# A change to a kernel

A Trainium2 kernel in Tile for eight cores. Each change is traced through the code before it is run; then its result is given, and at the end why.

## The inputs

From the reference program:

~~~python
kernel_name = 'mk_adj_preln_d2_adj_512_a17071'
~~~

The reference program's inputs, by name, type and shape, before any split over the cores:

~~~text
x: bfloat16 [32, 512, 512]
adj: bfloat16 [512, 512]
L0_gnn_Wq: bfloat16 [512, 512]
L0_gnn_bq: bfloat16 [512]
L0_gnn_Wk: bfloat16 [512, 512]
L0_gnn_bk: bfloat16 [512]
L0_gnn_Wv: bfloat16 [512, 512]
L0_gnn_bv: bfloat16 [512]
L1_gnn_weight: bfloat16 [512, 512]
L1_gnn_bias: bfloat16 [512]
~~~

## The kernel

This version passes the check below.

~~~python
from concourse import mybir
import concourse.bass as bass
from concourse import replica_groups as rg
from concourse.masks import make_identity
ACT = mybir.ActivationFunctionType
ALU = mybir.AluOpType
F32 = mybir.dt.float32
BF16 = mybir.dt.bfloat16
NB = 4
T = 4
D = 512
H = 8
HD = 64
VW = HD + 1
EPS = 1e-5
def input_shard_spec():
    return {"x": (("core_a", "core_b", "hbm"), None, None)}
def kernel(tc, ins, outs):
    nc = tc.nc
    out = outs[0]
    x = ins["x"]
    from contextlib import ExitStack
    with ExitStack() as st:
        const = st.enter_context(tc.tile_pool(name="const", bufs=1))
        work = st.enter_context(tc.tile_pool(name="work", bufs=2))
        small = st.enter_context(tc.tile_pool(name="small", bufs=4))
        psS = st.enter_context(tc.tile_pool(name="psS", bufs=2, space=bass.MemoryType.PSUM))
        psV = st.enter_context(tc.tile_pool(name="psV", bufs=1, space=bass.MemoryType.PSUM))
        psG = st.enter_context(tc.tile_pool(name="psG", bufs=3, space=bass.MemoryType.PSUM))
        xs = [const.tile([128, T, D], BF16, name=f"x{b}") for b in range(NB)]
        xv = [x[b].rearrange("(p i) d -> p i d", p=128) for b in range(NB)]
        wq = const.tile([128, 4, D], BF16, name="wq")
        wk = const.tile([128, 4, D], BF16, name="wk")
        wv = const.tile([128, 4, D], BF16, name="wv")
        wl = const.tile([128, 4, D], BF16, name="wl")
        adj = const.tile([128, T, D], BF16, name="adj")
        bqk = const.tile([128, 2, 4], BF16, name="bqk")
        bv = const.tile([128, D], BF16, name="bv")
        bl = const.tile([128, D], BF16, name="bl")
        wview = lambda k: ins[k].rearrange("(c p) o -> p c o", p=128)
        for i in range(T):
            eng = nc.sync if i % 2 == 0 else nc.scalar
            eng.dma_start(out=xs[0][:, i, :], in_=xv[0][:, i, :])
        nc.sync.dma_start(out=wq[:], in_=wview("L0_gnn_Wq"))
        nc.scalar.dma_start(out=wk[:], in_=wview("L0_gnn_Wk"))
        with nc.allow_non_contiguous_dma("per-partition biases"):
            nc.sync.dma_start(out=bqk[:, 0, :], in_=ins["L0_gnn_bq"].rearrange("(c p) -> p c", p=128))
            nc.sync.dma_start(out=bqk[:, 1, :], in_=ins["L0_gnn_bk"].rearrange("(c p) -> p c", p=128))
        nc.sync.dma_start(out=adj[:], in_=ins["adj"].rearrange("(p i) m -> p i m", p=128))
        nc.sync.dma_start(out=wv[:], in_=wview("L0_gnn_Wv"))
        nc.sync.dma_start(out=bv[:], in_=ins["L0_gnn_bv"][:].partition_broadcast(128))
        nc.sync.dma_start(out=xs[1][:], in_=xv[1])
        nc.sync.dma_start(out=wl[:], in_=wview("L1_gnn_weight"))
        nc.sync.dma_start(out=bl[:], in_=ins["L1_gnn_bias"][:].partition_broadcast(128))
        nc.sync.dma_start(out=xs[2][:], in_=xv[2])
        nc.sync.dma_start(out=xs[3][:], in_=xv[3])
        ident = const.tile([128, 128], BF16, name="ident")
        make_identity(nc, ident[:])
        mhalf = const.tile([128, 4], F32, name="mhalf")
        nc.gpsimd.memset(mhalf[:], -0.5)
        vaug = [const.tile([128, T, H, VW], BF16, name=f"vaug{k}") for k in range(2)]
        for k in range(2):
            nc.gpsimd.memset(vaug[k][:, :, :, HD:VW], 1.0)
        adjT = const.tile([128, T, D], BF16, name="adjT")
        maskT = const.tile([128, T, D], BF16, name="maskT")
        dis = const.tile([128, T], F32, name="dis")
        rcp_all = const.tile([128, NB, T, H], F32, name="rcp_all")
        def stats(src, i, mv):
            st6 = small.tile([128, 6], F32, name="st6", bufs=8)
            nc.vector.bn_stats(st6[:], src[:, i, :])
            nc.vector.bn_aggr(mv[:, i, :], st6[:])
        def rsqrt(mv, rstd, sl):
            ve = small.tile([128, T], F32, name="ve")
            n = sl.stop - sl.start
            nc.vector.tensor_scalar(ve[:, 0:n], mv[:, sl, 1], EPS, None, op0=ALU.add)
            nc.gpsimd.tensor_tensor(rstd[:, sl], ve[:, 0:n], mhalf[:, 0:n], op=ALU.pow)
        hTs, QTs, KTs, x2s = {}, {}, {}, {}
        xns, ln1s = {}, {}
        def ln1_stats(b, i):
            if i == 0:
                ln1s[b] = (small.tile([128, T, 2], F32, name="mv1"), small.tile([128, T], F32, name="rstd1"))
                xns[b] = work.tile([128, T, D], BF16, name="xn")
            stats(xs[b], i, ln1s[b][0])
        def ln1_rsqrt(b, i0, i1):
            rsqrt(*ln1s[b], slice(i0, i1))
        def ln1_apply(b, i):
            mv, rstd = ln1s[b]
            nc.vector.tensor_scalar(xns[b][:, i, :], xs[b][:, i, :], mv[:, i, 0:1], rstd[:, i:i + 1],
                                    op0=ALU.subtract, op1=ALU.mult)
        def transp(b, half):
            if half == 0:
                hTs[b] = work.tile([128, 4, D], BF16, name="hT")
            ps = psG.tile([128, 2, D], BF16, name="psg")
            for c in range(2):
                for i in range(T):
                    dt = 2 * half + c
                    nc.tensor.transpose(ps[:, c, i * 128:(i + 1) * 128], xns[b][:, i, dt * 128:(dt + 1) * 128], ident[:])
            nc.scalar.activation(hTs[b][:, 2 * half:2 * half + 2, :], ps[:], ACT.Relu)
        def proj_qk(b, p, which):
            dst = QTs if which == 0 else KTs
            if p == 0:
                dst[b] = work.tile([128, 4, D], BF16, name="QT" if which == 0 else "KT")
            w = wq if which == 0 else wk
            ps = psG.tile([128, D], F32, name="psg")
            for c in range(4):
                nc.tensor.matmul(ps[:], w[:, c, p * 128:(p + 1) * 128], hTs[b][:, c, :], start=c == 0, stop=c == 3)
            if which == 0 or p % 2 == 0:
                nc.scalar.activation(dst[b][:, p, :], ps[:], ACT.Identity, bias=bqk[:, which, p:p + 1])
            else:
                nc.vector.tensor_scalar(dst[b][:, p, :], ps[:], bqk[:, 1, p:p + 1], None, op0=ALU.add)
        def proj_v(b, j):
            ps = psG.tile([128, D], F32, name="psg")
            for c in range(4):
                nc.tensor.matmul(ps[:], hTs[b][:, c, j * 128:(j + 1) * 128], wv[:, c, :], start=c == 0, stop=c == 3)
            nc.scalar.copy(vaug[b % 2][:, j, :, 0:HD], ps[:].rearrange("p (h d) -> p h d", h=H))
        ws = {}
        def scores(b, p, g):
            if g == 0:
                ws[b, p] = work.tile([128, T, 2, D], BF16, name="w")
            w = ws[b, p]
            tiles = []
            for jj in range(2):
                j = 2 * g + jj
                ps = psS.tile([128, 2, D], F32, name="pss")
                for hh in range(2):
                    r = slice(64 * hh, 64 * hh + 64)
                    nc.tensor.matmul(ps[:, hh, :], KTs[b][r, p, j * 128:(j + 1) * 128], QTs[b][r, p, :], start=True, stop=True)
                tiles.append((j, ps))
            for j, ps in tiles:
                nc.scalar.activation(w[:, j, :, :], ps[:], ACT.Exp, scale=0.125)
                nc.vector.tensor_tensor(w[:, j, :, :], w[:, j, :, :],
                                        maskT[:, j, :].unsqueeze(1).to_broadcast([128, 2, D]), op=ALU.mult)
        def attend(b, p, half):
            if p == 0 and half == 0:
                x2s[b] = work.tile([128, T, D], BF16, name="x2", bufs=3)
            w = ws[b, p]
            ps = psV.tile([128, 2, 2, VW], F32, name="psv")
            for ii in range(2):
                i = 2 * half + ii
                for hh in range(2):
                    for j in range(T):
                        nc.tensor.matmul(ps[:, ii, hh, :], w[:, j, hh, i * 128:(i + 1) * 128],
                                         vaug[b % 2][:, j, 2 * p + hh, :], start=j == 0, stop=j == T - 1)
            rc = rcp_all[:, b, 2 * half:2 * half + 2, 2 * p:2 * p + 2]
            nc.vector.reciprocal(rc, ps[:, :, :, HD])
            o = x2s[b][:, 2 * half:2 * half + 2, p * 128:(p + 1) * 128].rearrange("p i (h d) -> p i h d", h=2)
            nc.vector.tensor_tensor(o, ps[:, :, :, 0:HD], rc.unsqueeze(3).to_broadcast([128, 2, 2, HD]), op=ALU.mult)
        xb1s, h2s, aTs = {}, {}, {}
        def resid1(b):
            xb1 = work.tile([128, T, D], BF16, name="xb1")
            nc.vector.tensor_tensor(xb1[:], xs[b][:], bv[:].unsqueeze(1).to_broadcast([128, T, D]), op=ALU.add)
            xb1s[b] = xb1
        ln2s = {}
        def ln2_stats(b, i):
            if i == 0:
                ln2s[b] = (small.tile([128, T, 2], F32, name="mv2"), small.tile([128, T], F32, name="rstd2"),
                           small.tile([128, T], F32, name="nmr"))
                h2s[b] = work.tile([128, T, D], BF16, name="h2")
            x2 = x2s[b]
            nc.vector.tensor_tensor(x2[:, i, :], x2[:, i, :], xb1s[b][:, i, :], op=ALU.add)
            stats(x2, i, ln2s[b][0])
        def ln2_rsqrt(b, i0, i1):
            rsqrt(ln2s[b][0], ln2s[b][1], slice(i0, i1))
        def ln2_apply(b, i0, i1):
            mv, rstd, nmr = ln2s[b]
            sl = slice(i0, i1)
            nc.vector.scalar_tensor_tensor(nmr[:, sl], mv[:, sl, 0], -1.0, rstd[:, sl], op0=ALU.mult, op1=ALU.mult)
            for i in range(i0, i1):
                nc.scalar.activation(h2s[b][:, i, :], x2s[b][:, i, :], ACT.Relu, bias=nmr[:, i:i + 1], scale=rstd[:, i:i + 1])
        def ln2_bias(b):
            nc.vector.tensor_tensor(x2s[b][:], x2s[b][:], bl[:].unsqueeze(1).to_broadcast([128, T, D]), op=ALU.add)
        def agg(b, c):
            if c == 0:
                aTs[b] = work.tile([128, 4, D], BF16, name="aT")
            ps = psG.tile([128, D], F32, name="psg")
            for m in range(T):
                nc.tensor.matmul(ps[:], h2s[b][:, m, c * 128:(c + 1) * 128], adjT[:, m, :], start=m == 0, stop=m == T - 1)
            nc.scalar.copy(aTs[b][:, c, :], ps[:])
        def agg_cols(b, i):
            if i == 0:
                aTs[b] = work.tile([128, 4, D], BF16, name="aT")
            ps = psG.tile([128, 4, 128], F32, name="psg")
            for c in range(4):
                for m in range(T):
                    nc.tensor.matmul(ps[:, c, :], h2s[b][:, m, c * 128:(c + 1) * 128], adjT[:, m, i * 128:(i + 1) * 128],
                                     start=m == 0, stop=m == T - 1)
            nc.scalar.copy(aTs[b][:, :, i * 128:(i + 1) * 128], ps[:])
        outs_sb = {}
        def outp(b, i):
            if i == 0:
                outs_sb[b] = work.tile([128, T, D], BF16, name="osb", bufs=2)
            ps = psG.tile([128, D], F32, name="psg")
            for c in range(4):
                nc.tensor.matmul(ps[:], aTs[b][:, c, i * 128:(i + 1) * 128], wl[:, c, :], start=c == 0, stop=c == 3)
            nc.vector.scalar_tensor_tensor(outs_sb[b][:, i, :], ps[:], dis[:, i:i + 1], x2s[b][:, i, :],
                                           op0=ALU.mult, op1=ALU.add)
        ov = out.rearrange("(r b) (p i) d -> b p r i d", r=8, p=128)
        recv_pool = st.enter_context(tc.tile_pool(name="recv", bufs=1))
        dram_pool = st.enter_context(tc.tile_pool(name="recvd", bufs=1, space=bass.MemoryType.DRAM))
        last = recv_pool.tile([128, 7, T, D], BF16, name="last")
        early = [dram_pool.tile([7, 128, T * D], BF16, name=f"early{b}") for b in range(NB - 1)]
        CH = 4
        cc = st.enter_context(tc.collective(replica_groups=[list(range(8))], sems=NB - 1 + CH,
                                            shared_outs=[last[:]] + [e[:] for e in early]))
        def send(b, piece=None):
            osb = outs_sb[b]
            if piece is None:
                sl = slice(0, T)
                sem = cc.sems[b]
            else:
                sl = slice(piece * T // CH, (piece + 1) * T // CH)
                sem = cc.sems[NB - 1 + piece]
            nc.sync.dma_start(out=ov[b][:, 0, sl, :], in_=osb[:, sl, :])
            for arm in tc.SwitchCoreId([mybir.EngineType.Pool, mybir.EngineType.SP], n=128):
                base = arm.logical - arm.logical % 8
                phys = [rg.logical_to_physical_core_id(base + r, arm.node_id_4) for r in range(8)]
                r = arm.logical % 8
                if r:
                    to = rg.CoreAddress.from_physical(phys[0])
                    mask = rg.get_dma_mask_from_physical(phys[r], phys[0])
                    if piece is None:
                        dst = early[b][r - 1]
                        src = osb[:].rearrange("p i d -> p (i d)")
                    else:
                        dst, src = last[:, r - 1, sl, :], osb[:, sl, :]
                    cc.remote_dma(dst, src, remote_sem=sem, pid=to.pnc, routing_id=to.rid, dma_engine_mask=mask)
                else:
                    total = sum(bin(rg.get_dma_mask_from_physical(phys[q], phys[0])).count("1") for q in range(1, 8))
                    got = early[b][:] if piece is None else last[:]
                    if b == 0:
                        cc.wait_entry_barrier(synchronizes=[got])
                    cc.wait_inc(sem, total, acquire=[got])
                    if piece is None:
                        dst = out.rearrange("(r b) (p i) d -> b r p (i d)", r=8, p=128)[b][1:8]
                        nc.sync.dma_start(out=dst, in_=got)
                    else:
                        nc.sync.dma_start(out=ov[b][:, 1:8, sl, :], in_=last[:, :, sl, :])
        deg = small.tile([128, T], F32, name="deg")
        pos = small.tile([128, T], F32, name="pos")
        def adj_transp(half):
            ps = psG.tile([128, 2, D], BF16, name="psg")
            cols = adj[:].rearrange("p i (q j) -> p i q j", j=T)
            for c in range(2):
                j = 2 * half + c
                for i in range(T):
                    nc.tensor.transpose(ps[:, c, i * 128:(i + 1) * 128], cols[:, i, :, j], ident[:])
            sl = slice(2 * half, 2 * half + 2)
            nc.scalar.copy(adjT[:, sl, :], ps[:])
            nc.vector.tensor_scalar(maskT[:, sl, :], adjT[:, sl, :], 0.0, None, op0=ALU.not_equal)
        def degrees():
            nc.vector.tensor_reduce(deg[:], adj[:], axis=mybir.AxisListType.X, op=ALU.add)
            nc.vector.tensor_scalar(pos[:], deg[:], 0.0, None, op0=ALU.is_gt)
            nc.vector.tensor_scalar(deg[:], deg[:], 1e-30, None, op0=ALU.max)
            nc.gpsimd.tensor_tensor(dis[:], deg[:], mhalf[:], op=ALU.pow)
        def adj_scale():
            nc.vector.tensor_tensor(dis[:], dis[:], pos[:], op=ALU.mult)
            for j in range(T):
                nc.vector.tensor_scalar(adjT[:, j, :], adjT[:, j, :], dis[:, j:j + 1], None, op0=ALU.mult)
        def p_pieces(b):
            qk = lambda p: [lambda: proj_qk(b, p, 0), lambda: proj_qk(b, p, 1)]
            r = [lambda: transp(b, 0), lambda: transp(b, 1)] + qk(0)
            r += [lambda j=j: proj_v(b, j) for j in range(T)]
            return r + qk(1) + qk(2) + qk(3)
        def l_pieces(b):
            r = [lambda c=c: agg(b, c) for c in range(4)]
            return r + [lambda i=i: outp(b, i) for i in range(3)] + [lambda: (outp(b, 3), send(b))]
        def v_pieces(b):
            v = {s: [] for s in range(8)}
            if b == 0:
                v[0] += [lambda i=i: ln1_stats(1, i) for i in range(2)]
                v[1] += [lambda i=i: ln1_stats(1, i) for i in range(2, T)] + [lambda: ln1_rsqrt(1, 0, T)]
                v[2] += [degrees]
                v[3] += [lambda i=i: ln1_apply(1, i) for i in range(T)]
                v[4] += [adj_scale]
            else:
                v[0] += [lambda i=i: ln2_stats(b - 1, i) for i in range(T)] + [lambda: ln2_rsqrt(b - 1, 0, T)]
                v[1] += [lambda: ln2_apply(b - 1, 0, T)]
                v[2] += [lambda: ln2_bias(b - 1)]
            if b + 2 < NB:
                for i in range(T):
                    v[3 + i] += [lambda i=i: ln1_stats(b + 2, i)]
                v[6] += [lambda: ln1_rsqrt(b + 2, 0, T)]
                v[7] += [lambda i=i: ln1_apply(b + 2, i) for i in range(T)]
            v[5] += [lambda: resid1(b)]
            return v
        ET = mybir.EngineType
        with tc.manual_schedule(engines={ET.PE, ET.DVE, ET.Activation, ET.Pool, ET.SP}):
            for i in range(3):
                ln1_stats(0, i)
                ln1_rsqrt(0, i, i + 1)
            ln1_apply(0, 0)
            ln1_stats(0, 3)
            ln1_rsqrt(0, 3, 4)
            for i in range(1, T):
                ln1_apply(0, i)
            first = p_pieces(0)
            for f in first[:4]:
                f()
            adj_transp(0)
            adj_transp(1)
            for b in range(NB):
                P = p_pieces(b + 1) if b + 1 < NB else []
                L = l_pieces(b - 1) if b > 0 else []
                late = []
                if b == 0:
                    own = first[4:]
                    plan = [own[0:2], own[2:6], own[6:8], own[8:10], P[0:4], P[4:7], P[7:10], P[10:14]]
                elif b < NB - 1:
                    plan = [P[0:3], P[3:6], P[6:8] + L[0:1], L[1:4], L[4:7], L[7:8] + P[8:10], P[10:12], P[12:14]]
                else:
                    late = L[6:8]
                    plan = [[], [], L[0:1], L[1:2], L[2:3], L[3:4], L[4:5], L[5:6]]
                V = v_pieces(b)
                for s in range(8):
                    p, g = s // 2, s % 2
                    scores(b, p, g)
                    for f in plan[s][:2]:
                        f()
                    if s >= 2:
                        attend(b, (s - 2) // 2, s % 2)
                    for f in plan[s][2:]:
                        f()
                    for f in V[s]:
                        f()
                if b < NB - 1:
                    for half in range(2):
                        attend(b, 3, half)
            for half in range(2):
                b = NB - 1
                attend(b, 3, half)
                for i in range(2 * half, 2 * half + 2):
                    ln2_stats(b, i)
                ln2_rsqrt(b, 2 * half, 2 * half + 2)
            for f in late:
                f()
            for half in range(2):
                ln2_apply(b, 2 * half, 2 * half + 2)
            ln2_bias(b)
            agg_cols(b, 0)
            for i in range(1, T):
                agg_cols(b, i)
                outp(b, i - 1)
                send(b, i - 1)
            outp(b, T - 1)
            send(b, T - 1)
~~~

## The check

Each version is built for the chip and then run in the instruction-level simulator with its race detector on. The run must end, and the outputs must be finite and agree with the reference within bounds. A version can fail by a data race, a semaphore race, a deadlock, NaN or inf, wrong values, a read of memory that it has not written, or a refusal by the build. The simulator fills memory that was never written with NaN and refuses most reads of bytes that still belong to an earlier tile. Tile gives a tile its slot at its first write; tiles of one tag take their slots in the order in which the code first writes them, while other ready work may be reordered; a deadlock over slots is found when the kernel is built.

## Change 1, to the kernel above

~~~diff
--- before.py
+++ after.py
@@ -128,6 +128,9 @@
                 tiles.append((j, ps))
             for j, ps in tiles:
                 nc.scalar.activation(w[:, j, :, :], ps[:], ACT.Exp, scale=0.125)
+        def masks(b, p, g):
+            w = ws[b, p]
+            for j in range(2 * g, 2 * g + 2):
                 nc.vector.tensor_tensor(w[:, j, :, :], w[:, j, :, :],
                                         maskT[:, j, :].unsqueeze(1).to_broadcast([128, 2, D]), op=ALU.mult)
         def attend(b, p, half):
@@ -148,7 +151,7 @@
         xb1s, h2s, aTs = {}, {}, {}
         def resid1(b):
             xb1 = work.tile([128, T, D], BF16, name="xb1")
-            nc.vector.tensor_tensor(xb1[:], xs[b][:], bv[:].unsqueeze(1).to_broadcast([128, T, D]), op=ALU.add)
+            nc.gpsimd.tensor_tensor(xb1[:], xs[b][:], bv[:].unsqueeze(1).to_broadcast([128, T, D]), op=ALU.add)
             xb1s[b] = xb1
         ln2s = {}
         def ln2_stats(b, i):
@@ -168,7 +171,7 @@
             for i in range(i0, i1):
                 nc.scalar.activation(h2s[b][:, i, :], x2s[b][:, i, :], ACT.Relu, bias=nmr[:, i:i + 1], scale=rstd[:, i:i + 1])
         def ln2_bias(b):
-            nc.vector.tensor_tensor(x2s[b][:], x2s[b][:], bl[:].unsqueeze(1).to_broadcast([128, T, D]), op=ALU.add)
+            nc.gpsimd.tensor_tensor(x2s[b][:], x2s[b][:], bl[:].unsqueeze(1).to_broadcast([128, T, D]), op=ALU.add)
         def agg(b, c):
             if c == 0:
                 aTs[b] = work.tile([128, 4, D], BF16, name="aT")
@@ -258,9 +261,11 @@
                 nc.vector.tensor_scalar(adjT[:, j, :], adjT[:, j, :], dis[:, j:j + 1], None, op0=ALU.mult)
         def p_pieces(b):
             qk = lambda p: [lambda: proj_qk(b, p, 0), lambda: proj_qk(b, p, 1)]
-            r = [lambda: transp(b, 0), lambda: transp(b, 1)] + qk(0)
-            r += [lambda j=j: proj_v(b, j) for j in range(T)]
-            return r + qk(1) + qk(2) + qk(3)
+            tr = [lambda: transp(b, 0), lambda: transp(b, 1)]
+            v = [lambda j=j: proj_v(b, j) for j in range(T)]
+            if b == 0:
+                return tr + qk(0) + v + qk(1) + qk(2) + qk(3)
+            return tr + qk(0) + qk(1) + v + qk(2) + qk(3)
         def l_pieces(b):
             r = [lambda c=c: agg(b, c) for c in range(4)]
             return r + [lambda i=i: outp(b, i) for i in range(3)] + [lambda: (outp(b, 3), send(b))]
@@ -269,18 +274,19 @@
             if b == 0:
                 v[0] += [lambda i=i: ln1_stats(1, i) for i in range(2)]
                 v[1] += [lambda i=i: ln1_stats(1, i) for i in range(2, T)] + [lambda: ln1_rsqrt(1, 0, T)]
-                v[2] += [degrees]
-                v[3] += [lambda i=i: ln1_apply(1, i) for i in range(T)]
-                v[4] += [adj_scale]
+                v[2] += [lambda i=i: ln1_apply(1, i) for i in range(T)]
+                v[3] += [degrees]
+                v[6] += [adj_scale]
             else:
-                v[0] += [lambda i=i: ln2_stats(b - 1, i) for i in range(T)] + [lambda: ln2_rsqrt(b - 1, 0, T)]
-                v[1] += [lambda: ln2_apply(b - 1, 0, T)]
-                v[2] += [lambda: ln2_bias(b - 1)]
+                v[1] += [lambda i=i: ln2_stats(b - 1, i) for i in range(2)] + [lambda: ln2_rsqrt(b - 1, 0, 2)]
+                v[2] += [lambda i=i: ln2_stats(b - 1, i) for i in range(2, T)] + [lambda: ln2_rsqrt(b - 1, 2, T)]
+                v[2] += [lambda: ln2_apply(b - 1, 0, 2)]
+                v[3] += [lambda: ln2_apply(b - 1, 2, T), lambda: ln2_bias(b - 1)]
             if b + 2 < NB:
-                for i in range(T):
-                    v[3 + i] += [lambda i=i: ln1_stats(b + 2, i)]
-                v[6] += [lambda: ln1_rsqrt(b + 2, 0, T)]
-                v[7] += [lambda i=i: ln1_apply(b + 2, i) for i in range(T)]
+                v[4] += [lambda i=i: ln1_stats(b + 2, i) for i in range(2)]
+                v[5] += [lambda i=i: ln1_stats(b + 2, i) for i in range(2, T)] + [lambda: ln1_rsqrt(b + 2, 0, T)]
+                v[6] += [lambda i=i: ln1_apply(b + 2, i) for i in range(2)]
+                v[7] += [lambda i=i: ln1_apply(b + 2, i) for i in range(2, T)]
             v[5] += [lambda: resid1(b)]
             return v
         ET = mybir.EngineType
@@ -298,41 +304,41 @@
                 f()
             adj_transp(0)
             adj_transp(1)
+            lag = []
             for b in range(NB):
                 P = p_pieces(b + 1) if b + 1 < NB else []
                 L = l_pieces(b - 1) if b > 0 else []
                 late = []
                 if b == 0:
-                    own = first[4:]
-                    plan = [own[0:2], own[2:6], own[6:8], own[8:10], P[0:4], P[4:7], P[7:10], P[10:14]]
+                    q = first[4:] + P
+                    plan = [q[3 * s:3 * s + 3] for s in range(8)]
                 elif b < NB - 1:
-                    plan = [P[0:3], P[3:6], P[6:8] + L[0:1], L[1:4], L[4:7], L[7:8] + P[8:10], P[10:12], P[12:14]]
+                    plan = [P[0:3], P[3:6], P[6:9], P[9:12], P[12:13] + L[0:2], P[13:14] + L[2:4], L[4:6], L[6:8]]
                 else:
-                    late = L[6:8]
-                    plan = [[], [], L[0:1], L[1:2], L[2:3], L[3:4], L[4:5], L[5:6]]
+                    plan = [[], [], [], L[0:1], L[1:3], L[3:5], L[5:6], L[6:7]]
+                    late = L[7:8]
                 V = v_pieces(b)
                 for s in range(8):
                     p, g = s // 2, s % 2
                     scores(b, p, g)
                     for f in plan[s][:2]:
                         f()
-                    if s >= 2:
-                        attend(b, (s - 2) // 2, s % 2)
+                    for f in V[s]:
+                        f()
+                    masks(b, p, g)
                     for f in plan[s][2:]:
                         f()
-                    for f in V[s]:
-                        f()
-                if b < NB - 1:
-                    for half in range(2):
-                        attend(b, 3, half)
+                    lag.append((b, p, g))
+                    if len(lag) > 2:
+                        attend(*lag.pop(0))
+            for f in late:
+                f()
             for half in range(2):
                 b = NB - 1
                 attend(b, 3, half)
                 for i in range(2 * half, 2 * half + 2):
                     ln2_stats(b, i)
                 ln2_rsqrt(b, 2 * half, 2 * half + 2)
-            for f in late:
-                f()
             for half in range(2):
                 ln2_apply(b, 2 * half, 2 * half + 2)
             ln2_bias(b)
~~~

### Trace

1. Hunks in the diff's order.
 - `scores` keeps the matmuls and Exp; the mask multiply moves to a new `masks(b, p, g)`, in place on `ws[b, p]` (tag `w`, 2 slots) with `maskT`.
 - `resid1` moves to `nc.gpsimd`: `xb1`, `xs`, `bv`.
 - `ln2_bias` moves to `nc.gpsimd`: `x2s`, `bl`.
 - `p_pieces` puts `qk(1)` before `v` for b > 0.
 - `v_pieces` moves ln1, `degrees`, `adj_scale`, and splits ln2 in halves over steps 1 to 3 (`mv2`, `rstd2`, `nmr`, `h2`, `x2`).
 - The main loop has new plans, V before `masks`, a `lag` list that drives `attend` across batches, and `late` moved before the tail.

2. Masks. Is w attended before it is masked? Step s runs `scores(b, p, g)`, then `plan[s][:2]`, V[s], `masks(b, p, g)`, `plan[s][2:]`, and then perhaps `attend`. The attend of (p, 0) reads all four j of w. `if len(lag) > 2` makes it run at step 2p+2, after masks g=0 (step 2p) and g=1 (step 2p+1). j runs 0,1 for g=0 and 2,3 for g=1, the rows that Exp wrote. `maskT` is written by the two `adj_transp` calls before the loop. The multiply is DVE on SBUF bf16, as before.

3. Lag. Global step 2 pops step 0. Batch 0 thus leaves (0,3,0) and (0,3,1), popped at steps 0 and 1 of b=1. After b=3, s=7 the list still holds (3,3,0) and (3,3,1); nothing pops them, and the tail's `attend(b, 3, half)` does those two. Each attend runs once.

4. Do the w slots deadlock under the manual order? Pair n is first written at global step 2n, and its last attend is at 2n+3. Pair n+2 takes the same slot at step 2n+4, later on every queue. At b=1: (0,3) ends at step 1 and (1,1) takes its slot at step 2. No cycle arises.

5. vaug across batches. The attends of (b-1, 3) now read `vaug[(b-1) % 2]` at steps 0 and 1 of batch b, while `proj_v(b+1, ...)` writes the same buffer. For b=1, P is tr 0-1, qk0 2-3, qk1 4-5, v 6-9; `plan[2]` is P[6:9], so the first proj_v stands at step 2, after both attends. Tile tracks that write-after-read. For b=0, q holds 10 + 14 = 24 pieces, 3 per step: v0..v2 at s=0 and v3 at s=1, both before the first attend at the end of s=2.

6. Projections before scores, b=0: qk1 at s=1 (needed s=2), qk2 at s=2 (needed s=4), qk3 finishes as q[9] at s=3 (needed s=6). P[0], P[1] at s=3 transpose `xns[1]`, written by `ln1_apply(1, i)` in V[2]. P ends at s=7, so batch 1 finds all its QT and KT. For b=1 and b=2, P[0] needs `xns[b+1]`, whose `ln1_apply` calls stood at V[6] and V[7] of batch b-1. Each reads statistics from V[4], V[5] and rstd from V[5]. These orders hold.

7. GPSIMD operands. `xb1`, `xs`, `bv`, `x2s`, `bl` are all SBUF; the Trainium skill's GPSIMD page bars only PSUM there. `resid1(b)` at V[5] precedes `ln2_stats(b, ...)` at V[1] of b+1, or in the tail for b=3. `ln2_bias(b-1)` in V[3] follows both `ln2_apply` halves; the `outp` calls that read it come later, on other engines, with Tile's waits. Each core touches only its own partitions in these elementwise ops.

8. degrees and adj_scale: `dis` is written at V[3] and scaled at V[6] of b=0; `adjT` is first used by agg at b=1, s=4. Closed by those positions.

9. ln2 halves. attend(b-1,3,0) ends step 0 and writes i=0,1 of x2 for the last head pair; V[1] runs stats on i=0,1. attend(b-1,3,1) ends step 1; V[2] runs stats on i=2,3, then `ln2_apply(b - 1, 0, 2)`. V[3] runs `ln2_apply(b - 1, 2, T)`. So h2 rows m=0,1 exist after V[2] and rows m=2,3 only after V[3]. The consumer is `agg(b-1, c)`, which loops `for m in range(T)` over `h2s[b][:, m, ...]` and needs all four.

10. Where does agg first stand? For b=1 and b=2: `P[12:13] + L[0:2]` is plan[4]; its first two pieces run before V[4] but after V[3]. All four rows are present.

11. For b=3: `plan = [[], [], [], L[0:1], L[1:3], ...]`. At s=3 the list has one entry, `agg(2, 0)`, and `for f in plan[s][:2]` takes it. The line after it is `for f in V[s]`, which runs `ln2_apply(2, 2, T)`. So the code order is agg(2,0), then the ACT writes `h2s[2][:, 2, :]` and `h2s[2][:, 3, :]`.

12. Can anything make the reader wait? Dependencies follow accesses already recorded in code order; at agg(2,0) the tile `h2s[2]` has been written in rows 0 and 1 only. The later ln2_apply is a write after that read, so it waits for the matmuls, not the reverse. The engines are listed in `manual_schedule`, which fixes each engine's own order, and that wait holds the ACT writes behind the PE matmuls, so no reorder puts it first. Rows 2 and 3 of the slot last held `h2s[0]` (tag h2, 2 slots: batches 0, 2). The matmuls with m=2 and m=3 therefore read bytes never written as this tile, still the earlier tile's.

13. Was this safe before? The old code put ln2_apply whole in V[1], and L[0:1] in plan[2]; the old order kept the write first. The split to V[3] together with L[0:1] in plan[3] inverts it.

14. Remaining places. x2 tag, 3 slots: x2[3] is first written at b=3, s=2; the last reader of x2[0] is outp(0,3) at b=1, s=7. osb[2] takes osb[0]'s slot after send(0) at b=1, s=7. `late` = L[7:8] holds outp(2,3) and send(2) before the tail's tile users. PSUM tags are unchanged: 4 + 1 + 3 banks.

15. Weighing. The one fault found is certain on every schedule: at b=3, s=3, agg(2,0) reads h2 rows 2 and 3 of batch 2 before their writes. No earlier fault turned up in batches 0 to 2. The forecast is that the simulator refuses that read as another tile's or unwritten bytes. Were the stale bytes accepted, wrong values would follow, but the check refuses such reads first.

Verdict before the run: it reads memory that it has not written, or goes out of bounds (chance of passing: 4 in 100).

### Result

The version read memory that it had not written, or went out of bounds.

~~~text
concourse.bass_interp.WorkerFailure: Worker process crashed during simulation: 1 (exit code 1), 3 (exit code 1), 5 (exit code 1), 6 (exit code 1), 7 (exit code 1), 8 (exit code 1)
Worker 1 raised RuntimeError: Attempt to read data for sbuf tensor h2_1873 (id: 122) accessed memory that's potentially conflicting with
- h2_750 (line 161, id: 75)
(The other workers' errors are in this exception's `raised`, and on stderr.)
~~~

## Trying a fix

Steps 11 and 12 found this fault. `h2_1873` (id 122) is `h2s[2]`, read by `agg(2, 0)`; `h2_750` (line 161, id 75) is `h2s[0]`, the slot's earlier tile. The agg must follow V[3]; moving it to step 4 keeps the split halves.

~~~diff
--- before.py
+++ after.py
@@ -316,5 +316,5 @@
                     plan = [P[0:3], P[3:6], P[6:9], P[9:12], P[12:13] + L[0:2], P[13:14] + L[2:4], L[4:6], L[6:8]]
                 else:
-                    plan = [[], [], [], L[0:1], L[1:3], L[3:5], L[5:6], L[6:7]]
+                    plan = [[], [], [], [], L[0:3], L[3:5], L[5:6], L[6:7]]
                     late = L[7:8]
                 V = v_pieces(b)
~~~

At b=3 the first three agg calls now stand in step 4, after both `ln2_apply` halves, as in batches 1 and 2. All eight L pieces still run once: 3 + 2 + 1 + 1 in the plan and one in `late`. `outp(2, 0)` in step 5 follows all four agg calls and the bias add. PSUM slots are taken in code order. The remaining risk is a fault hidden by the early stop, in the batch 3 tail or the sends. Chance of passing: 92 in 100.

The patched version passed the check.

The pass confirms that `agg(2, 0)` had to follow the second `ln2_apply` half; the patched version was not run on a chip. The patch cures the fault and keeps every split of the change. It gives up the place of `agg(2, 0)` in step 3, so step 4 holds three agg calls. Moving `ln2_apply(b - 1, 2, T)` to the end of V[2] would mend it too; no run tested that.

## Why change 1 failed

Two rules decide: Tile orders a read only after the writes that precede it in code order, and by the check's own text the simulator refuses most reads of bytes that still belong to an earlier tile, that of `agg(2, 0)` among them. In the kernel before the change, the whole `ln2_apply` stood in V[1], before `L[0:1]` at s = 2.

A chip would be harmed too (not run): the later writes wait for the matmuls, so batch 0's rows would enter `aTs[2]` and batch 2's output would be wrong.

The trace in hindsight. The forecast was right, by the right cause, and steps 11 and 12 decided it. The counts that the other moves rest on hold when recounted: the lag pops, the 24 pieces in `q`, the slots of `w`, `x2` and `h2`, and the 4 + 1 + 3 banks. Step 12 rested partly on a reading of `manual_schedule`, whose definition is not printed; the result bears out the read of another tile's bytes. The patched version alters only the plan of b = 3 and passes, so the other moves, closed in steps 2 to 10 and 14, stand together under the simulator; no run tested one of them alone.

To carry over. When a hand-ordered schedule splits a producer into parts at different steps, check that every consumer of the whole tile comes after the last part, counting which side of each step's slice (`[:2]` or `[2:]`) the consumer falls on, in each branch of the plan.
